# Scratch-tile layout for the masked output select in an S4D long-convolution kernel (raw Bass, five engines, hand-placed semaphores)

A Trainium2 kernel in raw Bass, reviewed for correctness before it was run.

## The reference

~~~python
import numpy as np
import jax
import jax.numpy as jnp
def _softmax(x, axis=-1):
    return jax.nn.softmax(x, axis=axis)
def _gelu(x):
    return jax.nn.gelu(x, approximate=True)
def _silu(x):
    return jax.nn.silu(x)
def _sigmoid(x):
    return jax.nn.sigmoid(x)
def _layernorm(x, axis=-1, eps=1e-05):
    m = jnp.mean(x, axis=axis, keepdims=True)
    v = jnp.var(x, axis=axis, keepdims=True)
    return (x - m) / jnp.sqrt(v + eps)
def _scatter_add(tgt, idx, src, axis=0):
    return tgt.at[idx].add(src)
def _segment_sum(src, seg, n):
    return jax.ops.segment_sum(src, seg, n)
kernel_name = 'mk_cond_resid_d1_seqx_r2_8d1098'
def setup_inputs(seed: int=0):
    np.random.seed(seed)
    _w = jnp.asarray
    def _rec_inputs():
        import jax
        import jax.numpy as jnp
        _rk = jax.random.key(seed)
        x = -0.0003929 + 0.9999 * jax.random.normal(jax.random.fold_in(_rk, 1), (64, 128, 2048), jnp.float32)
        _lenS = 128 - jax.random.randint(jax.random.fold_in(_rk, 7), (64,), 0, max(1, 128 // 4) + 1, jnp.int32)
        _lenS2 = 128 - jax.random.randint(jax.random.fold_in(_rk, 8), (64,), 0, max(1, 128 // 4) + 1, jnp.int32)
        itok_B_8_3872 = jax.random.randint(jax.random.fold_in(_rk, 11), (64,), 8, 3873, jnp.int32)
        return (x, itok_B_8_3872)
    x, itok_B_8_3872 = _rec_inputs()
    def _L0_cond_setup():
        import math
        import jax, jax.numpy as jnp
        import numpy as np
        H, N, B, L = (128, 64, 16, 2048)
        DT_MIN, DT_MAX = (0.001, 0.1)
        def _get_kernel(log_dt, C, log_A_real, A_imag, length):
            Cc = C[..., 0] + 1j * C[..., 1]
            dt = jnp.exp(log_dt)
            A = -jnp.exp(log_A_real) + 1j * A_imag
            dtA = A * dt[:, None]
            P = dtA[:, :, None] * jnp.arange(length, dtype=jnp.float32)
            Cs = Cc * (jnp.exp(dtA) - 1.0) / A
            K = 2.0 * jnp.einsum('hn,hnl->hl', Cs, jnp.exp(P)).real
            return K
        key = jax.random.key(seed)
        ks = jax.random.split(key, 6)
        u = jax.random.normal(ks[0], (B, H, L), dtype=jnp.float32)
        length = jax.random.randint(ks[1], (B,), 0, L)
        log_dt = jax.random.uniform(ks[2], (H,), dtype=jnp.float32) * (math.log(DT_MAX) - math.log(DT_MIN)) + math.log(DT_MIN)
        C = jax.random.normal(ks[3], (H, N, 2), dtype=jnp.float32)
        log_A_real = jnp.log(0.5 * jnp.ones((H, N), dtype=jnp.float32))
        A_imag = math.pi * jnp.broadcast_to(jnp.arange(N, dtype=jnp.float32), (H, N))
        D = jax.random.normal(ks[4], (H,), dtype=jnp.float32)
        return {'u': u, 'length': length, 'log_dt': log_dt, 'C': C, 'log_A_real': log_A_real, 'A_imag': A_imag, 'D': D}
    _L0_cond_all = _L0_cond_setup()
    _L0_cond_in = {k: v for k, v in _L0_cond_all.items() if k in ('log_dt', 'C', 'log_A_real', 'A_imag', 'D')}
    del _L0_cond_all
    return {'x': x, 'itok_B_8_3872': itok_B_8_3872, 'L0_cond_log_dt': _L0_cond_in['log_dt'], 'L0_cond_C': _L0_cond_in['C'], 'L0_cond_log_A_real': _L0_cond_in['log_A_real'], 'L0_cond_A_imag': _L0_cond_in['A_imag'], 'L0_cond_D': _L0_cond_in['D']}
def reference(x, itok_B_8_3872, L0_cond_log_dt, L0_cond_C, L0_cond_log_A_real, L0_cond_A_imag, L0_cond_D):
    import jax
    import jax.numpy as jnp
    def _L0_cond_ref(u, length, log_dt, C, log_A_real, A_imag, D):
        import math
        import jax, jax.numpy as jnp
        import numpy as np
        H, N, B, L = (128, 64, 16, 2048)
        DT_MIN, DT_MAX = (0.001, 0.1)
        def _get_kernel(log_dt, C, log_A_real, A_imag, length):
            Cc = C[..., 0] + 1j * C[..., 1]
            dt = jnp.exp(log_dt)
            A = -jnp.exp(log_A_real) + 1j * A_imag
            dtA = A * dt[:, None]
            P = dtA[:, :, None] * jnp.arange(length, dtype=jnp.float32)
            Cs = Cc * (jnp.exp(dtA) - 1.0) / A
            K = 2.0 * jnp.einsum('hn,hnl->hl', Cs, jnp.exp(P)).real
            return K
        Bq, Hq, Lq = u.shape
        mask = (jnp.arange(Lq) < length[:, None]).astype(u.dtype)
        u_m = u * mask[:, None, :]
        kernel = _get_kernel(log_dt, C, log_A_real, A_imag, Lq)
        n = 2 * Lq
        k_f = jnp.fft.rfft(kernel, n=n)
        u_f = jnp.fft.rfft(u_m, n=n)
        y = jnp.fft.irfft(u_f * k_f, n=n)[..., :Lq]
        y = y + u_m * D[:, None]
        return y * mask[:, None, :]
    x = x + _L0_cond_ref(x, itok_B_8_3872, L0_cond_log_dt, L0_cond_C, L0_cond_log_A_real, L0_cond_A_imag, L0_cond_D)
    return x
_drawn_inputs = setup_inputs
def setup_inputs(seed=0):
    import zlib
    import numpy as np
    out = dict(_drawn_inputs(seed))
    spreads = {'L0_cond_log_A_real': (-0.6931471824645996, 0.2)}
    factors = {}
    for name, (base, spread) in spreads.items():
        noise = np.random.default_rng([zlib.crc32(name.encode()), seed]).standard_normal(out[name].shape)
        drawn = base * np.exp(spread * noise) if base else spread * noise
        out[name] = jnp.asarray(drawn.astype(out[name].dtype))
    for name, factor in factors.items():
        out[name] = (out[name] * factor).astype(out[name].dtype)
    return out
~~~

## The kernel before

This version failed with a data race:

~~~text
RaceCondition: Single-core race (core 0)
WRITE(tick) without proper synchronization with prior op WRITE(tick) which is DVE instruction #157, but this WRITE is only synchronized with DVE instructions through #155.
Prior Instruction I-1773 : DVE Memset wait:S[s_y]>=1 out=[dt.float32@tick_set:[[1, 128], [1, 1]]] mode=Const constant=0 
Current Instruction I-1776 : DVE Memset wait:S[s_y]>=2 out=[dt.float32@tick_set:[[1, 128], [1, 1]]] mode=Const constant=0 
~~~

~~~python
import math
from contextlib import ExitStack
import concourse.bass as bass
from concourse import mybir
ALU = mybir.AluOpType
ACT = mybir.ActivationFunctionType
F32 = mybir.dt.float32
F32R = mybir.dt.float32r
I32 = mybir.dt.int32
B, H, L, N = 64, 128, 2048, 64
P = 128
BLK = 128
CHUNK = 2 * BLK
HALF = L // 2
CPH = HALF // CHUNK
NC = 2 * CPH
SQ = 16
SLOTS = 6
GROUPS = H // SLOTS
KROW = 384
PAD = BLK - 1
POWERS = [2 ** k for k in range(11)]
NPOW = len(POWERS)
R_POW = POWERS.index(CHUNK)
A_POW = POWERS.index(SQ)
EVERY = (NC - 1) * B
XSPLIT = 40
BANKS = 6
STEPS = [("Y1", 8), ("Y1", 12), ("bsel", 8), ("bsel", 12), ("Y1", 0), ("Y1", 4),
         ("B1", 8), ("B1", 12), ("B2", 8), ("B2", 12), ("Y2", 0), ("Y2", 4), ("Y2", 8), ("Y2", 12),
         ("bsel", 0), ("bsel", 4), ("X1", 8), ("X2", 8), ("X1", 12), ("X2", 12),
         ("B1", 0), ("B1", 4), ("B2", 0), ("B2", 4), ("K", 0), ("K", 4), ("K", 8), ("K", 12),
         ("X1", 0), ("X2", 0), ("X1", 4), ("X2", 4), ("R", 0), ("R", 4)]
T_BSEL = STEPS.index(("bsel", 4))
T_K = STEPS.index(("K", 0))
T_R = STEPS.index(("R", 0))
T_END = len(STEPS)
WARM_TABLES, WARM_LOOP, WARM_SCAN = 32, 18, 10
BY_VECTOR = [20, 21, 23, 26, 29, 31, 33]
def s4d_kernel(nc, x, length, log_dt, C, log_A_real, A_imag, D, out):
    ctx = ExitStack()
    with ctx:
        def sb(name, shape, dt=F32):
            return ctx.enter_context(nc.sbuf_tensor(name, shape, dt))
        def sem(name):
            return ctx.enter_context(nc.semaphore(name))
        krows = nc.dram_tensor("krows", [H, KROW], F32)
        prm = sb("prm", [P, 1 + N])
        cin = sb("cin", [P, 2 * N])
        aim = sb("aim", [P, N])
        dall = sb("dall", [P, H])
        dsel = sb("dsel", [P, 1])
        ilen = sb("ilen", [P, 1], I32)
        flen = sb("flen", [P, 1])
        ex0 = sb("ex0", [P, 1 + N])
        wide = sb("wide", [P, 3 * NPOW * N])
        em1 = sb("em1", [P, N])
        small = sb("small", [P, 7, N])
        lre_flat = sb("lre", [P, NPOW * N])
        NY = sb("NY", [P, SQ, 3, N])
        NR = sb("NR", [P, 3, 4, N])
        ksb = sb("ksb", [P, SQ, P])
        ident = sb("ident", [P, P])
        W1 = sb("W1", [P, 2, H, SQ])
        W2 = sb("W2", [P, 2, H, SQ])
        B1 = sb("B1", [P, H, SQ])
        B2 = sb("B2", [P, H, SQ])
        q1 = sb("q1", [P, NPOW * N])
        q2 = sb("q2", [P, NPOW * N])
        q3 = sb("q3", [P, NPOW * N])
        q4 = sb("q4", [P, NPOW * N])
        RV = sb("RV", [P, H, 8])
        bsel = sb("bsel", [P, H, SQ])
        tick = sb("tick", [P, 1])
        zpad = sb("zpad", [P, PAD])
        mask = sb("mask", [P, HALF], I32)
        xall = sb("xall", [P, SLOTS, HALF])
        xs = [xall[:, i, :] for i in range(SLOTS)]
        room = sb("room", [P, 8, NC * B])
        uhi = [sb(f"uhi{i}", [P, NC * B], F32R) for i in range(3)]
        ulo = [sb(f"ulo{i}", [P, NC * B], F32R) for i in range(3)]
        uod = [sb("uod0", [P, NC * B]), room[:, 4], sb("uod2", [P, NC * B])]
        zf = [room[:, i] for i in range(2)]
        turned = [room[:, 2 + i, 0:EVERY].rearrange("p (j b) -> p j b", b=B) for i in range(2)]
        mid = [sb(f"mid{i}", [P, 3, B]) for i in range(2)]
        zhi = [sb(f"zhi{i}", [P, NC * B], F32R) for i in range(2)]
        zlo = [sb(f"zlo{i}", [P, NC * B], F32R) for i in range(2)]
        ehi = [sb(f"ehi{i}", [P, P], F32R) for i in range(2)]
        elo = [sb(f"elo{i}", [P, P], F32R) for i in range(2)]
        eod = [sb(f"eod{i}", [P, P]) for i in range(2)]
        tw1, tw2 = (room[:, i].rearrange("p (a b c) -> p a b c", a=2, b=SQ) for i in (5, 6))
        pf = [sb("pf0", [P, 2, CHUNK]), room[:, 7].rearrange("p (a q) -> p a q", a=2)]
        fhi = [sb(f"fhi{i}", [P, CHUNK], F32R) for i in range(2)]
        flo = [sb(f"flo{i}", [P, CHUNK], F32R) for i in range(2)]
        traw = [sb(f"traw{i}", [P, CHUNK]) for i in range(2)]
        thi = [sb(f"thi{i}", [P, CHUNK], F32R) for i in range(2)]
        tlo = [sb(f"tlo{i}", [P, CHUNK], F32R) for i in range(2)]
        npn = NPOW * N
        def view(t, a=0):
            return t[:, a:a + npn].rearrange("p (k n) -> p k n", n=N)
        arg = view(q4)
        lre = view(lre_flat[:])
        NB = room[:].rearrange("p s t -> p (s t)").rearrange("p (i c n) -> p i c n", i=SQ, n=N)
        NX = xall[:, 3:SLOTS, :].rearrange("p s t -> p (s t)").rearrange("p (i c n) -> p i c n", i=SQ, n=N)
        w2_flat = W2[:].rearrange("p a h i -> p (a h i)")
        mag, sn, sh = (view(w2_flat, q * npn) for q in range(3))
        ang, lim = view(wide), view(wide, npn)
        whole = wide[:, 2 * npn:3 * npn]
        def bank(name):
            return ctx.enter_context(nc.psum_tensor(name, [P, 512], F32))
        xt = [bank("xt_even"), bank("xt_odd")]
        vb = [bank(f"v{i}") for i in range(2)]
        yb = [[bank(f"y{i}{k}") for k in range(2)] for i in range(2)]
        pro = [vb[0], vb[1], yb[0][0], yb[0][1], yb[1][0], yb[1][1]]
        l1r, norm, g_re, g_im, t1, t2, t3 = (small[:, i, :] for i in range(7))
        ar, ai = ex0[:, 1:1 + N], aim[:]
        s_prm = sem("s_prm")
        s_ca = sem("s_ca")
        s_len = sem("s_len")
        s_pool0 = sem("s_pool0")
        s_dve = sem("s_dve")
        s_gp = sem("s_gp")
        s_arg = sem("s_arg")
        s_ang = sem("s_ang")
        s_sin = sem("s_sin")
        s_lam = sem("s_lam")
        s_ex0 = sem("s_ex0")
        s_norm = sem("s_norm")
        s_g = sem("s_g")
        s_nb = sem("s_nb")
        s_ny = sem("s_ny")
        s_nx = sem("s_nx")
        s_nxp = sem("s_nxp")
        s_yneg = sem("s_yneg")
        s_xneg = sem("s_xneg")
        s_bdup = sem("s_bdup")
        s_fill = [sem(f"s_fill{b}") for b in range(BANKS)]
        s_free = [sem(f"s_free{b}") for b in range(BANKS)]
        s_rot = sem("s_rot")
        s_kfin = sem("s_kfin")
        s_xini = sem("s_xini")
        s_gpa = sem("s_gpa")
        s_kz = sem("s_kz")
        s_kd = sem("s_kd")
        s_x = [sem(f"s_x{i}") for i in range(SLOTS)]
        s_out = [sem(f"s_out{i}") for i in range(SLOTS)]
        s_t = [sem(f"s_t{i}") for i in range(2)]
        s_tr = sem("s_tr")
        s_et = sem("s_et")
        s_in = sem("s_in")
        s_turn1 = sem("s_turn1")
        s_mid1 = sem("s_mid1")
        s_pairs = sem("s_pairs")
        s_turn2 = sem("s_turn2")
        s_mid2 = sem("s_mid2")
        s_fours = sem("s_fours")
        s_mid3 = sem("s_mid3")
        s_evens = sem("s_evens")
        s_turn4 = sem("s_turn4")
        s_mid4 = sem("s_mid4")
        s_states = sem("s_states")
        s_intra = sem("s_intra")
        s_y = sem("s_y")
        s_uhi = sem("s_uhi")
        s_ulo = sem("s_ulo")
        s_uod = sem("s_uod")
        s_zhi = sem("s_zhi")
        s_zlo = sem("s_zlo")
        s_ehi = sem("s_ehi")
        s_elo = sem("s_elo")
        s_eod = sem("s_eod")
        s_fhi = sem("s_fhi")
        s_flo = sem("s_flo")
        s_thi = sem("s_thi")
        s_tlo = sem("s_tlo")
        s_pred = sem("s_pred")
        s_pf = sem("s_pf")
        x_v = x.rearrange("b h (m f t) -> h f b m t", f=2, t=CHUNK)
        o_v = out.rearrange("b h (m f t) -> h f b m t", f=2, t=CHUNK)
        def groups(eng, body):
            for j in range(SLOTS):
                body(0, j)
            with eng.Fori(1, GROUPS - 1) as g:
                for j in range(SLOTS):
                    body(g, j)
            for h in range((GROUPS - 1) * SLOTS, H):
                body(h // SLOTS, h % SLOTS)
        def e_bank(j):
            return yb[(j + 1) % 2][1][:, 0:2 * P]
        def on(g, j, d):
            return g + (j + d) // SLOTS, (j + d) % SLOTS
        def chan(g, j):
            return g * SLOTS + j
        def chunks(t):
            return t[:, 0:NC * B].rearrange("p (c b) -> p c b", b=B)
        def exists(g, j, d):
            return not isinstance(g, int) or 0 <= chan(g, j) + d < H
        def half(n):
            return slice(SQ // 2, SQ) if n == 0 else slice(0, SQ // 2)
        def level(eng, link, table, re, im, first, temps, k, lo=0, hi=N):
            m = 2 ** k
            old, new = slice(SQ - m, SQ), slice(SQ - 2 * m, SQ - m)
            c, s = (t[:, first + k, lo:hi].unsqueeze(1).broadcast_to([P, m, hi - lo]) for t in (lre, lim))
            rc, is_, rs, ic = (t[:, 0:(hi - lo) * m].rearrange("p (m n) -> p m n", m=m) for t in temps)
            eng.tensor_tensor(rc, table[:, old, re, lo:hi], c, ALU.mult)
            eng.tensor_tensor(is_, table[:, old, im, lo:hi], s, ALU.mult)
            eng.tensor_tensor(rs, table[:, old, re, lo:hi], s, ALU.mult)
            link(eng.tensor_tensor(ic, table[:, old, im, lo:hi], c, ALU.mult))
            eng.tensor_tensor(table[:, new, re, lo:hi], rc, is_, ALU.subtract)
            return eng.tensor_tensor(table[:, new, im, lo:hi], rs, ic, ALU.add)
        def minus(eng, table, n):
            return eng.tensor_scalar(table[:, half(n), 2, :], table[:, half(n), 0, :], -1.0, None, ALU.mult)
        def filled(eng, t):
            eng.wait_ge(s_fill[t % BANKS], t // BANKS + 1)
        def four(t):
            return pro[t % BANKS][:].rearrange("p (i h) -> p i h", h=H)
        def place(t):
            table, i = STEPS[t]
            if table == "K":
                return ksb[:, i:i + 4, :]
            whole = {"Y1": W1[:, 1], "Y2": W2[:, 1], "X1": W1[:, 0], "X2": W2[:, 0], "B1": B1[:], "B2": B2[:],
                     "bsel": bsel[:], "R": RV[:]}[table]
            return whole[:, :, i:i + 4].rearrange("p h i -> p i h")
        block = ctx.enter_context(nc.Block())
        @block.sync
        def _(sp):
            sp.dma_start(prm[:, 0:1], log_dt.rearrange("(h a) -> h a", a=1)).then_inc(s_prm, 16)
            sp.dma_start(prm[:, 1:1 + N], log_A_real).then_inc(s_prm, 16)
            sp.dma_start(cin[:], C.rearrange("h n c -> h (n c)")).then_inc(s_ca, 16)
            sp.dma_start(aim[:], A_imag).then_inc(s_ca, 16)
            sp.dma_start(dall[:], D.rearrange("(a h) -> a h", a=1).broadcast_to([P, H])).then_inc(s_len, 16)
            for f in range(2):
                sp.dma_start(ilen[f * B:(f + 1) * B, :], length.rearrange("(b a) -> b a", a=1)).then_inc(s_len, 16)
            def load_x(g, j):
                for f in range(2):
                    sp.dma_start(xs[j][f * B:(f + 1) * B, :].rearrange("p (m t) -> p m t", t=CHUNK),
                                 x_v[chan(g, j), f]).then_inc(s_x[j], 16)
            def store(g, j, m=slice(0, CPH)):
                for f in range(2):
                    sp.dma_start(o_v[chan(g, j), f, :, m],
                                 xs[j][f * B:(f + 1) * B, :].rearrange("p (m t) -> p m t", t=CHUNK)[:, m]
                                 ).then_inc(s_out[j], 16)
            def load_t(g, j):
                src = bass.AP(krows.ap().tensor, chan(g, j) * KROW, [[1, P], [1, CHUNK]])
                sp.dma_start(traw[j % 2][:], src).then_inc(s_t[j % 2], 16)
            for j in range(3):
                load_x(0, j)
            sp.wait_ge(s_pool0, 1)
            sp.dma_start(krows.ap()[:, CHUNK:CHUNK + PAD], zpad[:]).then_inc(s_kz, 16)
            sp.wait_ge(s_kfin, 1)
            for c in range(8):
                dst = bass.AP(krows.ap().tensor, c * KROW, [[SQ, SQ], [8 * KROW, SQ], [1, SQ]])
                sp.dma_start(dst, ksb[c * SQ:(c + 1) * SQ, :, c * SQ:(c + 1) * SQ]).then_inc(s_kd, 16)
            sp.wait_ge(s_kz, 16)
            sp.wait_ge(s_kd, 16 * 8)
            for j in range(2):
                load_t(0, j)
            def slot(g, j):
                h = chan(g, j)
                if exists(g, j, 3):
                    if exists(g, j, -3):
                        sp.wait_ge(s_out[(j + 3) % SLOTS], 32 * on(g, j, 3)[0])
                    load_x(*on(g, j, 3))
                if exists(g, j, 2):
                    sp.wait_ge(s_intra, h + 1)
                    load_t(*on(g, j, 2))
                if exists(g, j, -1):
                    sp.wait_ge(s_pred, 2 * h)
                    store(*on(g, j, -1))
            filled(sp, T_END - 1)
            groups(sp, slot)
            last = ((H - 1) // SLOTS, (H - 1) % SLOTS)
            for part in range(2):
                sp.wait_ge(s_pred, 2 * H - 1 + part)
                store(*last, slice(part * CPH // 2, (part + 1) * CPH // 2))
            for j in range(SLOTS):
                sp.wait_ge(s_out[j], 32 * len(range(j, H, SLOTS)) + (32 if j == last[1] else 0))
        @block.gpsimd
        def _(pool):
            done = [0]
            def link(ins):
                done[0] += 1
                ins.then_inc(s_gp, 1)
                pool.wait_ge(s_gp, done[0])
            link(pool.memset(zpad[:], 0.0))
            link(pool.memset(ident[:], 0.0))
            link(pool.affine_select(out=ident[:], in_=ident[:], compare_op=ALU.not_equal, fill=1.0, base=0,
                                    pattern=[[-1, P]], channel_multiplier=1))
            link(pool.iota(mask[0:B, :], pattern=[[2 * CHUNK, CPH], [1, CHUNK]], base=0, channel_multiplier=0))
            link(pool.iota(mask[B:P, :], pattern=[[2 * CHUNK, CPH], [1, CHUNK]], base=CHUNK, channel_multiplier=0))
            pool.engine_nop().then_inc(s_pool0, 1)
            pool.wait_ge(s_ex0, 1)
            pool.wait_ge(s_ca, 16 * 2)
            c_re = cin[:].rearrange("p (n c) -> p c n", c=2)[:, 0, :]
            c_im = cin[:].rearrange("p (n c) -> p c n", c=2)[:, 1, :]
            pool.tensor_tensor(t1, ar, ar, ALU.mult)
            link(pool.tensor_tensor(t2, ai, ai, ALU.mult))
            pool.tensor_tensor(norm, t1, t2, ALU.add).then_inc(s_norm, 1)
            link(pool.tensor_tensor(t3, c_im, ai, ALU.mult))
            link(pool.tensor_tensor(g_re, c_re, ar, ALU.mult))
            link(pool.tensor_tensor(g_re, t3, g_re, ALU.subtract))
            link(pool.tensor_tensor(t3, c_im, ar, ALU.mult))
            link(pool.tensor_tensor(g_im, c_re, ai, ALU.mult))
            link(pool.tensor_tensor(g_im, g_im, t3, ALU.add))
            pool.wait_ge(s_norm, 2)
            pool.tensor_tensor(g_re, g_re, norm, ALU.mult).then_inc(s_g, 1)
            pool.tensor_tensor(g_im, g_im, norm, ALU.mult).then_inc(s_g, 1)
            pool.memset(NB[:, SQ - 1, 1, :], 1.0)
            link(pool.memset(NB[:, SQ - 1, 2, :], 0.0))
            pool.wait_ge(s_lam, 1)
            room_x = W1[:, 0].rearrange("p h i -> p (h i)")
            temps = [room_x[:, q * SQ // 2 * N:(q + 1) * SQ // 2 * N] for q in range(4)]
            link(level(pool, link, NB, 1, 2, 0, temps, 0))
            link(level(pool, link, NB, 1, 2, 0, temps, 1))
            level(pool, link, NB, 1, 2, 0, temps, 2).then_inc(s_nb, 1)
            pool.wait_ge(s_nb, 1)
            level(pool, link, NB, 1, 2, 0, temps, 3).then_inc(s_nb, 1)
            pool.wait_ge(s_nx, 1)
            part = SQ // 2 * (N - XSPLIT)
            temps = [wide[:, a:a + part] for a in (0, part, 2 * npn, 2 * npn + part)]
            level(pool, link, NX, 0, 1, A_POW, temps, 3, XSPLIT, N).then_inc(s_nxp, 1)
            for t in range(T_R - BANKS, T_R):
                pool.wait_ge(s_free[t % BANKS], t // BANKS + 1)
            def f_low(g, j):
                pool.wait_ge(s_fhi, chan(g, j) + 1)
                if exists(g, j, -2):
                    pool.wait_ge(s_y, 2 * chan(g, j) - 2)
                pool.tensor_tensor(flo[j % 2][:], pf[j % 2][:, 1, ::-1], fhi[j % 2][:].bitcast(F32),
                                   ALU.subtract).then_inc(s_flo, 1)
            def t_low(g, j):
                pool.wait_ge(s_thi, chan(g, j) + 1)
                pool.tensor_tensor(tlo[j % 2][:], traw[j % 2][:, ::-1], thi[j % 2][:].bitcast(F32),
                                   ALU.subtract).then_inc(s_tlo, 1)
            def channel(g, j):
                h, k = chan(g, j), j % 2
                w1 = W1[:, :, h].unsqueeze(3).broadcast_to([P, 2, SQ, SQ])
                w2 = W2[:, :, h].unsqueeze(3).broadcast_to([P, 2, SQ, SQ])
                b1 = B1[:, h].unsqueeze(1).unsqueeze(1).broadcast_to([P, 2, SQ, SQ])
                b2 = B2[:, h].unsqueeze(1).unsqueeze(1).broadcast_to([P, 2, SQ, SQ])
                if exists(g, j, -1):
                    pool.wait_ge(s_pf, h)
                pool.tensor_tensor(tw1[:], w1, b1, ALU.mult).then_inc(s_gpa, 1)
                pool.tensor_tensor(tw2[:], w2, b2, ALU.mult).then_inc(s_gpa, 1)
                if exists(g, j, -2):
                    f_low(*on(g, j, -2))
                    pool.wait_ge(s_et, h - 1)
                    pool.wait_ge(s_flo, h - 1)
                pool.wait_ge(s_gpa, 2 * h + 2)
                pool.tensor_tensor(pf[k][:], tw1[:].rearrange("p a b c -> p a (b c)"),
                                   tw2[:].rearrange("p a b c -> p a (b c)"), ALU.subtract).then_inc(s_pf, 1)
                if exists(g, j, -2):
                    t_low(*on(g, j, -2))
            groups(pool, channel)
            for h in (H - 2, H - 1):
                f_low(h // SLOTS, h % SLOTS)
                t_low(h // SLOTS, h % SLOTS)
        @block.scalar
        def _(act):
            def copy(dst, src):
                return act.activation(dst, src, ACT.Copy)
            def x_high(g, j):
                act.wait_ge(s_tr, 2 * chan(g, j) + 1)
                copy(uhi[j % 3][:], xt[0][:]).then_inc(s_uhi, 1)
            def x_odd(g, j):
                act.wait_ge(s_tr, 2 * chan(g, j) + 2)
                copy(uod[j % 3][:], xt[1][:]).then_inc(s_uod, 1)
            act.wait_ge(s_arg, 1)
            for k in range(1, len(POWERS[::2])):
                act.activation(arg[:, k, :], arg[:, 0, :], ACT.Copy, scale=float(POWERS[2 * k])).then_inc(s_arg, 1)
            x_high(0, 0)
            x_odd(0, 0)
            act.wait_ge(s_ang, 1)
            flat = ang.rearrange("p k n -> p (k n)")
            act.activation(sn.rearrange("p k n -> p (k n)"), flat, ACT.Sin)
            act.activation(sh.rearrange("p k n -> p (k n)"), flat, ACT.Sin, scale=0.5).then_inc(s_sin, 1)
            act.wait_ge(s_lam, 1)
            copy(NX[:, SQ - 1, 0, :], lre[:, 0, :])
            copy(NX[:, SQ - 1, 1, :], lim[:, 0, :]).then_inc(s_xini, 1)
            def outer(n):
                act.wait_ge(s_nb, n + 1)
                copy(NB[:, half(n), 0, :], NB[:, half(n), 1, :]).then_inc(s_bdup, 1)
                copy(NB[:, half(n), 3, :], NB[:, half(n), 2, :]).then_inc(s_bdup, 1)
            def take(first, last):
                for t in range(first, last + 1):
                    if t not in BY_VECTOR:
                        filled(act, t)
                        copy(place(t), four(t)).then_inc(s_free[t % BANKS], 1)
            take(0, 1)
            outer(0)
            take(2, 3)
            act.wait_ge(s_lam, 2)
            copy(NR[:, :, 0, :], lre[:, R_POW:, :]).then_inc(s_rot, 1)
            copy(NR[:, :, 1, :], lre[:, R_POW:, :]).then_inc(s_rot, 1)
            act.activation(NR[:, :, 2, :], lim[:, R_POW:, :], ACT.Copy, scale=-1.0).then_inc(s_rot, 1)
            copy(NR[:, :, 3, :], lim[:, R_POW:, :]).then_inc(s_rot, 1)
            take(4, 13)
            outer(1)
            take(14, T_END - 1)
            def e_high(g, j):
                act.wait_ge(s_et, chan(g, j) + 1)
                copy(ehi[j % 2][:], e_bank(j)[:, 0:P]).then_inc(s_ehi, 1)
            def e_odd(g, j):
                copy(eod[j % 2][:], e_bank(j)[:, P:2 * P]).then_inc(s_eod, 1)
            def f_high(g, j):
                act.wait_ge(s_pf, chan(g, j) + 1)
                if exists(g, j, -2):
                    act.wait_ge(s_y, 2 * chan(g, j) - 2)
                copy(fhi[j % 2][:], pf[j % 2][:, 1, ::-1]).then_inc(s_fhi, 1)
            def t_high(g, j):
                act.wait_ge(s_t[j % 2], 16 * (chan(g, 0) // 2 + j // 2 + 1))
                copy(thi[j % 2][:], traw[j % 2][:, ::-1]).then_inc(s_thi, 1)
            def turned_halves(dst, src):
                copy(dst[0:N], src[N:P])
                return copy(dst[N:P], src[0:N])
            def turn_odds(g, j):
                act.wait_ge(s_in, chan(g, j) + 1)
                v = chunks(vb[j % 2])
                copy(chunks(zf[j % 2])[:, 1], v[:, 1])
                turned_halves(turned[j % 2][:, 0:3], v[:, 1:6:2]).then_inc(s_turn1, 1)
            def turn_pairs(g, j):
                act.wait_ge(s_pairs, chan(g, j) + 1)
                turned_halves(turned[j % 2][:, 3:5], chunks(zf[j % 2])[:, 2:5:2]).then_inc(s_turn2, 1)
            def turn_evens(g, j):
                act.wait_ge(s_evens, chan(g, j) + 1)
                turned_halves(turned[j % 2][:, 0:3], chunks(zf[j % 2])[:, 2:7:2]).then_inc(s_turn4, 1)
            def z_high(g, j):
                act.wait_ge(s_states, chan(g, j) + 1)
                copy(zhi[j % 2][:, B:], zf[j % 2][:, B:]).then_inc(s_zhi, 1)
            def slot(g, j):
                here, one, two = (g, j), on(g, j, 1), on(g, j, 2)
                has0, has1, has2 = exists(g, j, 0), exists(g, j, 1), exists(g, j, 2)
                if has0:
                    turn_evens(*here)
                if has1:
                    f_high(*one)
                    turn_odds(*one)
                    t_high(*one)
                if has0:
                    z_high(*here)
                if has2:
                    x_high(*two)
                    e_high(*two)
                    e_odd(*two)
                if has1:
                    turn_pairs(*one)
                if has2:
                    x_odd(*two)
            e_high(0, 0)
            e_odd(0, 0)
            slot(-1, SLOTS - 1)
            groups(act, slot)
        @block.vector
        def _(dve):
            done = [0]
            def link(ins):
                done[0] += 1
                ins.then_inc(s_dve, 1)
                dve.wait_ge(s_dve, done[0])
            def less(dst, src, high):
                return dve.tensor_tensor(dst, src, high.bitcast(F32), ALU.subtract)
            def x_low(g, j):
                dve.wait_ge(s_uhi, chan(g, j) + 1)
                less(ulo[j % 3][:], xt[0][:], uhi[j % 3][:]).then_inc(s_ulo, 1)
            LOG2E = 1.0 / math.log(2.0)
            LN2A = 0.693359375
            LN2B = math.log(2.0) - LN2A
            ROUND = 1.5 * 2.0 ** 23
            def reduced(step, k, r, src):
                if step == 0:
                    return dve.tensor_scalar(r, src, -87.0, 87.0, ALU.max, ALU.min)
                if step == 1:
                    return dve.tensor_scalar(k, r, LOG2E, ROUND, ALU.mult, ALU.add)
                if step == 2:
                    return dve.tensor_scalar(k, k, ROUND, None, ALU.subtract)
                part = LN2A if step == 3 else LN2B
                return dve.scalar_tensor_tensor(out=r, in0=k, scalar=-part, in1=r, op0=ALU.mult, op1=ALU.add)
            def series(q, k, r, two_k):
                dve.tensor_scalar(two_k.bitcast(I32), k, 127.0, float(2 ** 23), ALU.add, ALU.mult)
                link(dve.tensor_scalar(q, r, 1.0 / math.factorial(7), None, ALU.mult))
                for d in range(6, 0, -1):
                    link(dve.scalar_tensor_tensor(out=q, in0=q, scalar=1.0 / math.factorial(d), in1=r,
                                                  op0=ALU.add, op1=ALU.mult))
            def times_two_k(dst, q, two_k):
                return dve.scalar_tensor_tensor(out=dst, in0=q, scalar=1.0, in1=two_k, op0=ALU.add, op1=ALU.mult)
            def combine(lo, hi):
                m, s, f, re, im, t = (v[:, lo:hi, :] for v in (mag, sh, sn, lre, lim, view(q1)))
                link(dve.scalar_tensor_tensor(out=t, in0=s, scalar=-2.0, in1=s, op0=ALU.mult, op1=ALU.mult))
                dve.tensor_tensor(im, m, f, ALU.mult)
                link(dve.tensor_tensor(t, m, t, ALU.mult))
                dve.tensor_tensor(re, m, t, ALU.add).then_inc(s_lam, 1)
            dve.wait_ge(s_prm, 16 * 2)
            k, r, q = whole[:, 0:1 + N], q2[:, 0:1 + N], q3[:, 0:1 + N]
            for step in range(5):
                link(reduced(step, k, r, prm[:]))
            series(q, k, r, k)
            times_two_k(ex0[:], q, k).then_inc(s_ex0, 1)
            dve.wait_ge(s_ex0, 1)
            dve.wait_ge(s_ca, 16 * 2)
            dt = ex0[:, 0:1]
            dve.tensor_scalar(arg[:, 0, :], ex0[:, 1:1 + N], dt, -1.0, ALU.mult, ALU.mult).then_inc(s_arg, 1)
            link(dve.tensor_scalar(ang[:, 0, :], aim[:], dt, None, ALU.mult))
            for k in range(1, NPOW):
                ins = dve.tensor_scalar(ang[:, k, :], ang[:, 0, :], float(POWERS[k]), None, ALU.mult)
            link(ins)
            c1 = 6.28125
            c2 = round((2 * math.pi - c1) * 2 ** 21) / 2 ** 21
            c3 = 2 * math.pi - c1 - c2
            flat = ang.rearrange("p k n -> p (k n)")
            def reduced_angle(step):
                if step == 0:
                    return dve.tensor_scalar(q1[:], flat, 1.0 / (2 * math.pi), ROUND, ALU.mult, ALU.add)
                if step == 1:
                    return dve.tensor_scalar(q1[:], q1[:], ROUND, None, ALU.subtract)
                return dve.scalar_tensor_tensor(out=flat, in0=q1[:], scalar=-(c1, c2, c3)[step - 2], in1=flat,
                                                op0=ALU.mult, op1=ALU.add)
            def take_turns(ins):
                done[0] += 1
                ins.then_inc(s_dve, 1)
                dve.wait_ge(s_dve, done[0] - 1)
            n = len(POWERS[::2]) * N
            k, r, q, src = whole[:, 0:n], q2[:, 0:n], q3[:, 0:n], arg[:, 0:len(POWERS[::2]), :].rearrange("p k n -> p (k n)")
            for step in range(5):
                take_turns(reduced_angle(step))
                if step == 0:
                    dve.wait_ge(s_arg, len(POWERS[::2]))
                take_turns(reduced(step, k, r, src))
            link(dve.tensor_scalar(flat, flat, 3.1415925, -3.1415925, ALU.min, ALU.max))
            dve.engine_nop().then_inc(s_ang, 1)
            series(q, k, r, k)
            dve.wait_ge(s_norm, 1)
            dve.reciprocal(norm, norm)
            link(times_two_k(mag[:, 0:NPOW:2, :], q.rearrange("p (k n) -> p k n", n=N),
                             k.rearrange("p (k n) -> p k n", n=N)))
            dve.tensor_scalar(norm, norm, 2.0, None, ALU.mult).then_inc(s_norm, 1)
            link(dve.tensor_tensor(mag[:, 1:NPOW:2, :], mag[:, 0:NPOW - 1:2, :], mag[:, 0:NPOW - 1:2, :], ALU.mult))
            dve.wait_ge(s_sin, 1)
            combine(0, R_POW)
            link(dve.tensor_tensor(q[:, 0:N], q[:, 0:N], k[:, 0:N], ALU.mult))
            link(dve.scalar_tensor_tensor(out=em1[:], in0=k[:, 0:N], scalar=-1.0, in1=q[:, 0:N],
                                          op0=ALU.add, op1=ALU.add))
            dve.wait_ge(s_lam, 1)
            l1i = lim[:, 0, :]
            dve.wait_ge(s_g, 2)
            dve.tensor_tensor(t1, l1i, g_im, ALU.mult)
            dve.tensor_tensor(t3, l1i, g_re, ALU.mult)
            link(dve.tensor_tensor(l1r, em1[:], q1[:, 0:N], ALU.add))
            dve.tensor_tensor(t2, l1r, g_re, ALU.mult)
            link(dve.tensor_tensor(l1r, l1r, g_im, ALU.mult))
            dve.tensor_tensor(NY[:, SQ - 1, 1, :], t2, t1, ALU.add)
            link(dve.tensor_tensor(NY[:, SQ - 1, 0, :], t3, l1r, ALU.subtract))
            temps = [q1, q2, q3, q4]
            link(level(dve, link, NY, 1, 0, A_POW, temps, 0))
            link(level(dve, link, NY, 1, 0, A_POW, temps, 1))
            level(dve, link, NY, 1, 0, A_POW, temps, 2).then_inc(s_ny, 1)
            dve.wait_ge(s_ny, 1)
            minus(dve, NY, 0).then_inc(s_yneg, 1)
            level(dve, link, NY, 1, 0, A_POW, temps, 3).then_inc(s_ny, 1)
            dve.wait_ge(s_ny, 2)
            minus(dve, NY, 1).then_inc(s_yneg, 1)
            combine(R_POW, NPOW)
            dve.wait_ge(s_xini, 1)
            link(level(dve, link, NX, 0, 1, A_POW, temps, 0))
            link(level(dve, link, NX, 0, 1, A_POW, temps, 1))
            level(dve, link, NX, 0, 1, A_POW, temps, 2).then_inc(s_nx, 1)
            dve.wait_ge(s_nx, 1)
            minus(dve, NX, 0).then_inc(s_xneg, 1)
            level(dve, link, NX, 0, 1, A_POW, temps, 3, 0, XSPLIT).then_inc(s_nx, 1)
            dve.wait_ge(s_nx, 2)
            dve.wait_ge(s_nxp, 1)
            minus(dve, NX, 1).then_inc(s_xneg, 1)
            dve.wait_ge(s_len, 48)
            dve.wait_ge(s_pool0, 1)
            dve.tensor_copy(flen[:], ilen[:])
            link(dve.tensor_reduce(dsel[:], ident[:, SQ - 1:P:SQ], mybir.AxisListType.X, ALU.add))
            link(dve.tensor_scalar(dall[:], dall[:], 1.0, dsel[:, 0:1], ALU.add, ALU.mult))
            def take(t):
                filled(dve, t)
                dve.tensor_copy(place(t), four(t)).then_inc(s_free[t % BANKS], 1)
            k0 = ksb[:].rearrange("p g (c i) -> p g c i", i=SQ)[:, :, :, SQ - 1]
            for t in BY_VECTOR:
                take(t)
                if t == T_K + 2:
                    for k in range(T_K, T_K + 4):
                        dve.wait_ge(s_free[k % BANKS], k // BANKS + 1)
                    dve.tensor_tensor(k0, k0, dall[:].rearrange("p (g c) -> p g c", c=8),
                                      ALU.add).then_inc(s_kfin, 1)
            x_low(0, 0)
            for k in range(2):
                dve.memset(zhi[k][:, 0:B].bitcast(F32), 0.0)
                dve.memset(zlo[k][:, 0:B].bitcast(F32), 0.0)
            link(dve.tensor_scalar(mask[:], mask[:], flen[:, 0:1], None, ALU.is_lt))
            def e_low(g, j):
                dve.wait_ge(s_eod, chan(g, j) + 1)
                less(elo[j % 2][:], e_bank(j)[:, 0:P], ehi[j % 2][:]).then_inc(s_elo, 1)
            def choose(g, j, part):
                a = part * 512
                dve.memset(tick[:], 0.0)
                dve.copy_predicated(xs[j][:, a:a + 512], mask[:, a:a + 512], yb[j % 2][part][:]).then_inc(s_pred, 1)
            def times(out, src, h, k, other):
                return dve.scalar_tensor_tensor(out=out, in0=src, scalar=RV[:, h, k:k + 1], in1=other,
                                                op0=ALU.mult, op1=ALU.add)
            def pairs(g, j):
                h, v, z, m, w = chan(g, j), chunks(vb[j % 2]), chunks(zf[j % 2]), mid[j % 2], turned[j % 2]
                dve.wait_ge(s_turn1, h + 1)
                times(m[:], w[:, 0:3], h, 1, v[:, 2:7:2]).then_inc(s_mid1, 1)
                dve.wait_ge(s_mid1, h + 1)
                times(z[:, 2:7:2], v[:, 1:6:2], h, 0, m[:]).then_inc(s_pairs, 1)
            def fours(g, j):
                h, z, m, w = chan(g, j), chunks(zf[j % 2]), mid[j % 2], turned[j % 2]
                dve.wait_ge(s_turn2, h + 1)
                times(m[:, 0:2], w[:, 3:5], h, 3, z[:, 4:7:2]).then_inc(s_mid2, 1)
                dve.wait_ge(s_mid2, h + 1)
                times(z[:, 6:3:-2], z[:, 4:1:-2], h, 2, m[:, 1::-1]).then_inc(s_fours, 1)
                dve.wait_ge(s_fours, h + 1)
                times(m[:, 2], w[:, 3], h, 5, z[:, 6]).then_inc(s_mid3, 1)
                dve.wait_ge(s_mid3, h + 1)
                times(z[:, 6], z[:, 2], h, 4, m[:, 2]).then_inc(s_evens, 1)
            def odds(g, j):
                h, v, z, m, w = chan(g, j), chunks(vb[j % 2]), chunks(zf[j % 2]), mid[j % 2], turned[j % 2]
                dve.wait_ge(s_turn4, h + 1)
                times(m[:], w[:, 0:3], h, 1, v[:, 3:8:2]).then_inc(s_mid4, 1)
                dve.wait_ge(s_mid4, h + 1)
                times(z[:, 3:8:2], z[:, 2:7:2], h, 0, m[:]).then_inc(s_states, 1)
            def z_low(g, j):
                dve.wait_ge(s_zhi, chan(g, j) + 1)
                less(zlo[j % 2][:, B:], zf[j % 2][:, B:], zhi[j % 2][:, B:]).then_inc(s_zlo, 1)
            def slot(g, j):
                h = chan(g, j)
                here, one, two, back = (g, j), on(g, j, 1), on(g, j, 2), on(g, j, -1)
                has0, has1, has2, hasb = exists(g, j, 0), exists(g, j, 1), exists(g, j, 2), exists(g, j, -1)
                if hasb:
                    dve.wait_ge(s_y, 2 * h - 1)
                    choose(*back, 0)
                    dve.wait_ge(s_y, 2 * h)
                    choose(*back, 1)
                if has0:
                    odds(*here)
                if has1:
                    pairs(*one)
                if has0:
                    z_low(*here)
                if has2:
                    x_low(*two)
                    e_low(*two)
                if has1:
                    fours(*one)
            e_low(0, 0)
            for t in range(T_R, T_END):
                dve.wait_ge(s_free[t % BANKS], t // BANKS + 1)
            slot(-1, SLOTS - 1)
            groups(dve, slot)
            for part in range(2):
                dve.wait_ge(s_y, 2 * H - 1 + part)
                choose((H - 1) // SLOTS, (H - 1) % SLOTS, part)
        @block.tensor
        def _(pe):
            pe.wait_ge(s_pool0, 1)
            def keep_warm(n, bank):
                for _ in range(n):
                    pe.transpose(bank[:, 0:P], ident[:], ident[:])
            def turn_x(g, j, par):
                pe.wait_ge(s_x[j], 32 * (g + 1))
                if exists(g, j, -1):
                    pe.wait_ge(s_uod if par else s_ulo, chan(g, j))
                for c in range(CPH):
                    b = 2 * c + par
                    mm = pe.transpose(xt[par][:, c * P:(c + 1) * P], xs[j][:, b * BLK:(b + 1) * BLK], ident[:])
                mm.then_inc(s_tr, 1)
            def turn_e(g, j):
                pe.wait_ge(s_pf, chan(g, j) + 1)
                if exists(g, j, -3):
                    pe.wait_ge(s_pred, 2 * chan(g, j) - 4)
                pe.transpose(e_bank(j)[:, 0:P], pf[j % 2][:, 0, 0:P], ident[:])
                pe.transpose(e_bank(j)[:, P:2 * P], pf[j % 2][:, 0, P:2 * P], ident[:]).then_inc(s_et, 1)
            def three(o, a_hi, a_lo, b_hi, b_lo, start, stop):
                pe.matmul(o, a_hi, b_hi, start=start, stop=False, skip_group_check=True)
                pe.matmul(o, a_hi, b_lo, start=False, stop=False, skip_group_check=True)
                return pe.matmul(o, a_lo, b_hi, start=False, stop=stop, skip_group_check=True)
            def chunk_sums(g, j):
                h, k = chan(g, j), j % 2
                cols = slice(0, EVERY)
                v = vb[k][:, B:NC * B]
                pe.wait_ge(s_uhi, h + 1)
                pe.wait_ge(s_elo, h + 1)
                pe.wait_ge(s_ulo, h + 1)
                if exists(g, j, -2):
                    pe.wait_ge(s_mid4, h - 1)
                three(v, ehi[k][:], elo[k][:], uhi[j % 3][:, cols], ulo[j % 3][:, cols], True, False)
                pe.wait_ge(s_eod, h + 1)
                pe.wait_ge(s_uod, h + 1)
                pe.matmul(v, eod[k][:], uod[j % 3][:, cols], start=False, stop=True,
                          skip_group_check=True).then_inc(s_in, 1)
            def y_cols(g, j, c):
                return yb[j % 2][c // 2][:, (c % 2) * CHUNK:(c % 2 + 1) * CHUNK]
            def toep_even(g, j, c):
                k, b = j % 2, slice(c * P, (c + 1) * P)
                if c == 0:
                    pe.wait_ge(s_tlo, chan(g, j) + 1)
                    if exists(g, j, -2):
                        pe.wait_ge(s_pred, 2 * chan(g, j) - 2)
                three(y_cols(g, j, c), uhi[j % 3][:, b], ulo[j % 3][:, b], thi[k][:], tlo[k][:], c % 2 == 0, False)
            def toep_odd(g, j, c):
                k, b = j % 2, slice(c * P, (c + 1) * P)
                mm = pe.matmul(y_cols(g, j, c)[:, BLK:2 * BLK], uod[j % 3][:, b], traw[k][:, :BLK - 1:-1], start=False,
                               stop=False, skip_group_check=True)
                if c == CPH - 1:
                    mm.then_inc(s_intra, 1)
            def from_state(g, j, c):
                k, b = j % 2, slice(c * P, (c + 1) * P)
                if c == 0:
                    pe.wait_ge(s_flo, chan(g, j) + 1)
                    pe.wait_ge(s_zlo, chan(g, j) + 1)
                mm = three(y_cols(g, j, c), zhi[k][:, b], zlo[k][:, b], fhi[k][:], flo[k][:], False, c % 2 == 1)
                if c % 2:
                    mm.then_inc(s_y, 1)
            def slot(g, j):
                here, one, two = (g, j), on(g, j, 1), on(g, j, 2)
                has0, has1, has2 = exists(g, j, 0), exists(g, j, 1), exists(g, j, 2)
                if has1:
                    chunk_sums(*one)
                if has2:
                    turn_x(*two, 0)
                    turn_x(*two, 1)
                if has0:
                    for c in range(2):
                        toep_even(*here, c)
                        toep_odd(*here, c)
                if has2:
                    turn_e(*two)
                if has0:
                    for c in range(2, CPH):
                        toep_even(*here, c)
                        toep_odd(*here, c)
                    for c in range(CPH):
                        from_state(*here, c)
            natural = {"Y1": (NY, 1), "Y2": (NY, 0), "X1": (NX, 0), "X2": (NX, 1), "B1": (NB, 0), "B2": (NB, 2),
                       "bsel": (NB, 1)}
            def turn(first, last):
                for t in range(first, last + 1):
                    name, i = STEPS[t]
                    if t >= BANKS:
                        pe.wait_ge(s_free[t % BANKS], t // BANKS)
                    for r in range(4):
                        if name == "R":
                            n = min(i + r, 5)
                            src = NR[:, n // 2, 2 * (n % 2):2 * (n % 2) + 2, :]
                        else:
                            table, plane = natural[name]
                            src = table[:, i + r, plane:plane + 2, :]
                        mm = pe.transpose(pro[t % BANKS][:, r * P:(r + 1) * P], src.rearrange("p c n -> p (c n)"),
                                          ident[:])
                    mm.then_inc(s_fill[t % BANKS], 1)
            turn_x(0, 0, 0)
            turn_x(0, 0, 1)
            pe.wait_ge(s_lam, 1)
            keep_warm(WARM_TABLES, pro[BANKS - 1])
            pe.wait_ge(s_yneg, 1)
            turn(0, 1)
            pe.wait_ge(s_nb, 1)
            turn(2, 3)
            pe.wait_ge(s_yneg, 2)
            turn(4, 5)
            pe.wait_ge(s_bdup, 2)
            turn(6, 13)
            pe.wait_ge(s_nb, 2)
            turn(14, 15)
            pe.wait_ge(s_xneg, 1)
            turn(16, 19)
            pe.wait_ge(s_bdup, 4)
            turn(20, 23)
            for t in (T_BSEL - 1, T_BSEL):
                pe.wait_ge(s_free[t % BANKS], t // BANKS + 1)
            for g in range(H // 8):
                t = T_K + g // 4
                if g % 4 == 0:
                    pe.wait_ge(s_free[t % BANKS], t // BANKS)
                mm = pe.matmul(pro[t % BANKS][:, (g % 4) * P:(g % 4 + 1) * P],
                               W1[:, 1, 8 * g:8 * g + 8, :].rearrange("p c i -> p (c i)"),
                               bsel[:, 8 * g:8 * g + 8, :].rearrange("p c i -> p (c i)"), start=True, stop=True)
                if g % 4 == 3:
                    mm.then_inc(s_fill[t % BANKS], 1)
            pe.wait_ge(s_xneg, 2)
            turn(T_K + 4, T_R - 1)
            pe.wait_ge(s_rot, 4)
            turn(T_R, T_END - 1)
            for t in range(T_END - BANKS, T_END):
                pe.wait_ge(s_free[t % BANKS], t // BANKS + 1)
            keep_warm(WARM_LOOP, vb[1])
            turn_e(0, 0)
            slot(-1, SLOTS - 1)
            groups(pe, slot)
_INS = ['x', 'itok_B_8_3872', 'L0_cond_log_dt', 'L0_cond_C', 'L0_cond_log_A_real', 'L0_cond_A_imag', 'L0_cond_D']
def kernel(**inputs):
    import numpy as _np
    import concourse.bacc as _bacc
    from concourse import mybir as _mybir
    from concourse.bass_utils import run_bass_kernel_spmd as _run
    nc = _bacc.Bacc("TRN2", target_bir_lowering=False, num_devices=1)
    arrays, args = {}, []
    for name in _INS:
        a = _np.ascontiguousarray(inputs[name])
        arrays[f"in_{name}_dram"] = a
        args.append(nc.dram_tensor(f"in_{name}_dram", a.shape, _mybir.dt.from_np(a.dtype), kind="ExternalInput").ap())
    out = nc.dram_tensor("out_0_dram", inputs["x"].shape, _mybir.dt.float32, kind="ExternalOutput").ap()
    s4d_kernel(nc, *args, out)
    r = _run(nc, [arrays], core_ids=[0])
    return r.results[0]["out_0_dram"]
~~~

## The change

The kernel computes `x + S4D(x)` for 128 channels. It builds SSM tables in a prologue, then pipelines the channels through chunk sums, a state scan, Toeplitz matmuls and a predicated overwrite of `x`. `choose` runs twice per channel, each time placing a one-element memset ahead of the `copy_predicated` that moves one half of the result from PSUM into `xs`. The scratch tile `tick` now has two columns, one per half, so each half's memset writes its own column and the two need no ordering between them.

~~~diff
--- before.py
+++ after.py
@@ -70,9 +70,9 @@
         q3 = sb("q3", [P, NPOW * N])
         q4 = sb("q4", [P, NPOW * N])
         RV = sb("RV", [P, H, 8])
         bsel = sb("bsel", [P, H, SQ])
-        tick = sb("tick", [P, 1])
+        tick = sb("tick", [P, 2])
         zpad = sb("zpad", [P, PAD])
         mask = sb("mask", [P, HALF], I32)
         xall = sb("xall", [P, SLOTS, HALF])
         xs = [xall[:, i, :] for i in range(SLOTS)]
@@ -593,9 +593,9 @@
                 dve.wait_ge(s_eod, chan(g, j) + 1)
                 less(elo[j % 2][:], e_bank(j)[:, 0:P], ehi[j % 2][:]).then_inc(s_elo, 1)
             def choose(g, j, part):
                 a = part * 512
-                dve.memset(tick[:], 0.0)
+                dve.memset(tick[:, part:part + 1], 0.0)
                 dve.copy_predicated(xs[j][:, a:a + 512], mask[:, a:a + 512], yb[j % 2][part][:]).then_inc(s_pred, 1)
             def times(out, src, h, k, other):
                 return dve.scalar_tensor_tensor(out=out, in0=src, scalar=RV[:, h, k:k + 1], in1=other,
                                                 op0=ALU.mult, op1=ALU.add)
~~~

## The check

The check is the build for the chip, then a run in the instruction-level simulator with its race detector on. The run must end, and the outputs must be finite and agree with the reference within bounds. The ways it can end:

A. it passes
B. a data race: two accesses to the same memory (SBUF, PSUM or DRAM) that nothing orders, a PSUM bank conflict among them
C. a semaphore race: a wait that different increments can meet, or an increment or clear that is not ordered with a wait and can change what the wait sees
D. deadlock or hang: instructions wait on each other for ever, whether the build finds the cycle, the simulator stops, or the run times out
E. NaN or inf turns up in an output or on the way
F. wrong values: finite, but they differ from the reference by more than the check allows
G. a read of memory that was never written or still holds another tile's data, or an access out of bounds
H. the build refuses the kernel: no space, an operand or instruction that the hardware rules do not allow, or a check of the builder such as low-precision accumulation
I. the chip stops the program with an error

## The review, before the run

**The reported pair.** The tool message says the engine is known complete through DVE #155 when the second memset issues. Counting the DVE stream to the first `choose` puts the last op of `fours` (the one that increments `s_evens`) at #156 and the first memset at #157. #155 is then the `s_mid3` producer, which DVE has waited on. So the detector assumes in-order completion per engine and, in this stretch of the DVE stream, advances only at semaphore waits. With `tick[:, part:part + 1]` the two memsets of one channel touch different 4-byte words and no longer overlap.

**Same column, next channel.** The part 0 memset in slot h and the one in slot h+1 write the same word. Between them DVE runs `odds(*here)`, which contains `dve.wait_ge(s_mid4, h + 1)`. The `s_mid4` increment comes from an instruction after both memsets of slot h, so the wait covers both columns. Every slot with `hasb` also has `has0`, including h = 127. The two trailing `choose` calls for channel 127 come after the `s_mid4` wait of slot 127. In slots -1 and 0 `hasb` is false. Nothing reads `tick`.

**Code after the first `choose`, which the earlier failure left unjudged:**
- `xs`: the load of channel h+3 waits for `s_out` of h-3. The store of h-1 waits for `s_pred` 2h. DVE's write follows the PE reads through `s_y`. The two predicated halves are columns 0:512 and 512:1024.
- `yb`: `toep_even(h)` waits for `s_pred` 2h-2, which is channel h-2 chosen. `turn_e(h+2)` borrows `yb[(h+1)%2][1]` and waits for `s_pred` 2h, which is channel h-1 chosen. Before channel h+1 reuses that bank, `chunk_sums(h+2)` waits for `s_elo` and `s_eod` at h+3.
- `vb`: `chunk_sums(h+1)` waits for `s_mid4` h, the last reader of channel h-1.
- `xt`: the next transposes wait for `s_ulo` and `s_uod`. ACT and DVE never read one bank together, since `x_low` waits for `s_uhi` and `e_low` for `s_eod`.
- `zf`, `turned`, `mid`: each reuse is ordered through `s_in`, `s_mid4`, `s_evens`, `s_turn2`, `s_mid2` or `s_mid3`. The read of `zf` by `z_low(h-1)` precedes `e_low(h+1)` on DVE, and ACT inherits that through `s_elo` and `s_in`.
- `zhi`, `zlo`, `fhi`, `flo`: writers wait for `s_y` covering channel h-2 of the same parity.
- `traw`, `thi`, `tlo`: `load_t(h+2)` waits for `s_intra` h+1. `thi` and `tlo` inherit that order through `s_t` and `s_thi`.
- `uhi`, `ulo`, `uod` rotate by three. Rewrites follow `s_tr` for h+2, and PE issues that after slot h-1.
- `pf`, `tw1`, `tw2`: ordered by `s_pf`, `s_et`, `s_flo` and `s_gpa`.

**Counts.** `s_y` and `s_pred` gain two per channel and end at 256, matching the last waits 2H-1 and 2H. For slot j = 1, `s_out` ends at 32·22 + 32 = 736, because the last channel is stored in four DMAs. `groups` covers g = 0, 1..19, then h = 120..127. Six slots keep the `j % 2` and `j % 3` rotations continuous.

**Progress.** With Pool's `channel` for h+2 counted in slot h, the slot-h waits of PE, ACT, DVE, Pool and SP lead only to earlier slots or to earlier points of the same slot. `turn_e(h+2)` needs `choose(h-1, 1)`, which is first in DVE slot h and needs only PE slot h-1. No cycle was found.

**Space and build.** Named SBUF tensors total about 199 KB per partition, below the roughly 208 KiB usable that the Trainium skill's SBUF page gives. The change adds 4 bytes. PSUM uses all 8 banks, as before. The memset is a one-element fp32 column at an aligned address.

**Numerics.** No value path changes. For t < length, causality lets the unmasked input stand in for the masked one. `k0` carries `1 + D`, and later positions keep `x`.

**Least trusted place.** `choose` and its neighbours deserve the least trust: memset ordering across slots depends wholly on `s_mid4`, and the numerical result has no evidence from the failed run.

A 0.85, B 0.06, C 0.01, D 0.02, E 0.01, F 0.03, G 0.01, H 0.01, I 0.00

Forecast: A

## The result

The version passed the check. It also gave the right result on a Trainium2 chip.

## Why

**The reported pair.** In the old code both memsets of one `choose` pair wrote all of `tick`. The DVE stream can be counted with each standalone wait left out and the `engine_nop` included. It has 137 instructions up to and including `e_low(0, 0)`, 8 in `slot(-1, SLOTS - 1)` and 11 in slot 0. The first memset of slot 1 is therefore #157, as printed. The last four instructions of slot 0 are `fours(*one)`: #155 increments `s_mid3`, and #156 increments `s_evens`.

DVE waits on `s_mid3` itself with `dve.wait_ge(s_mid3, h + 1)`, and on nothing that #156 or #157 signals. The waits on `s_y` in slot 1 are met by PE, which had seen DVE only up to earlier points. Hence "only synchronized with DVE instructions through #155". Program order on one engine did not satisfy the detector.

**Why the edit is enough.** With `dve.memset(tick[:, part:part + 1], 0.0)` the two memsets of a slot share no bytes. The same column is written again one slot later. In between, `odds` issues an instruction that increments `s_mid4` and then waits: `dve.wait_ge(s_mid4, h + 1)`. That instruction comes after both memsets. In slots that have a next channel, the waits on `s_mid1`, `s_mid2`, `s_fours` and `s_mid3` follow as well.

The two final `choose` calls come after the `odds` of slot 127. No instruction reads `tick`, so its contents cannot reach the output.

The failed run and the passing one differ only in these two `tick` lines. The shared word was therefore the whole of what stopped the earlier version; the code after the report needed no other change to pass.

**A small slip here.** Indexing the column by `j % 2` instead of `part` would give both memsets of a slot the same word again, which is the printed race (not run).

**The PSUM bank shared by results and transposes.** In slot h, `turn_e` for channel h+2 writes `yb[(h+1)%2][1]`, the bank from which `choose` takes the second half of channel h-1. The order comes from `pe.wait_ge(s_pred, 2 * chan(g, j) - 4)`, which is 2h here: all of channel h-1 has been chosen. With `- 6` in its place, the waits left in that PE slot reach only `s_pred` 2h-2 and DVE work issued before that `choose`. The transpose could then overwrite unread results (not run).

Before the Toeplitz matmuls of channel h+1 take the bank back, `chunk_sums` for channel h+2 waits for `s_elo` and `s_eod` at h+3. The readers of the transposed data have then finished.

**The predicated write.** `copy_predicated` starts after `dve.wait_ge(s_y, 2 * h - 1)` for bank 0 and after `2 * h` for bank 1. PE may still fill the second bank while the first is read, and the banks differ. The two halves of `xs` are disjoint column ranges. The store of every channel but the last waits with `sp.wait_ge(s_pred, 2 * h)`; the last is stored in two parts, after `2 * H - 1` and `2 * H`.

**Numerics.** Only the scratch tile changed. `k0` receives `1 + D`, so the PSUM result already holds `x`. Positions beyond `length` keep the loaded `x`. The passing comparison agrees with this.

**Not settled.** No run leaves a wait out, so which of the other waits are individually necessary is not shown. Nor is it shown whether the memsets are needed at all, or whether a wait between the two memsets would have served as well (not run).

## On a chip

A simulator pass shows that the accesses it ran are ordered under its model, but not that every timing on a chip behaves; the Trainium skill's PSUM page says engines that meet in one bank and quadrant on the chip raise an error and can return wrong data. Here the stated result narrows that gap, since the version also gave the right result on a Trainium2 chip, though how many runs that covers is not shown.

## The review in hindsight

The forecast was right. The deciding step was to place the report in the instruction stream: #155 as the producer of `s_mid3`, #157 as the first memset. It then asked for each column separately what orders its next write. That gave the detector's rule, and the rule was applied to the pair one slot apart as well as to the reported pair. The full count supports the numbers, although the review gave only the end of it.

One statement is too strong: "memset ordering across slots depends wholly on `s_mid4`". In every slot with a next channel, DVE also waits on `s_mid1`, `s_mid2`, `s_fours` and `s_mid3`, all signalled by its own later instructions. In slot 127, `z_low` waits for `s_zhi`, which ACT raises only after `s_states`, signalled by the last instruction of `odds`. The place named as least trusted was thus held by several waits. The error did not affect the forecast.

## What to carry to other kernels

When a race report names two instructions of one engine, count the stream to find which completion the engine last waited on; program order alone did not satisfy the detector here. If the fix splits a scratch buffer, check the next reuse of each part as well as the reported pair, and name the wait between them that covers completion of the earlier write; a wait that merely lies between is not enough, as the `s_y` wait here shows. A detector that stops at its first report says nothing about the code after it, so trace that code anew.
